# A change to a kernel

A Trainium2 kernel in Tile for eight cores. Each change is traced through the code before it is run; then its result is given, and at the end why.

## The inputs

From the reference program:

~~~python
kernel_name = 'mk_adj_resnorm_d4_adj_r2_037baf'
~~~

The reference program's inputs, by name, type and shape, before any split over the cores:

~~~text
x: bfloat16 [4096, 128]
adj: bfloat16 [4096, 4096]
L0_gnn_d_list: bfloat16 [3, 4096]
L0_gnn_weight: bfloat16 [128, 128]
L0_gnn_filt: bfloat16 [3, 4096]
L0_gnn_bias: bfloat16 [128]
L1_gnn_t: bfloat16 [1]
L1_gnn_alpha: bfloat16 [1]
L1_gnn_W: bfloat16 [128, 128]
L1_gnn_b: bfloat16 [128]
L2_gnn_W1: bfloat16 [128, 128]
L2_gnn_b1: bfloat16 [128]
L2_gnn_W2: bfloat16 [128, 128]
L2_gnn_b2: bfloat16 [128]
L3_gnn_W: bfloat16 [128, 256]
L3_gnn_b: bfloat16 [128]
~~~

## The kernel

This version passes the check below.

~~~python
import concourse.bass as bass
from concourse import mybir
BF = mybir.dt.bfloat16
F32 = mybir.dt.float32
U32 = mybir.dt.uint32
U16 = mybir.dt.uint16
ALU = mybir.AluOpType
AF = mybir.ActivationFunctionType
AX = mybir.AxisListType
C8 = ("core_a", "core_b", "hbm")
G8 = [list(range(8))]
NB = 4
R = 8
def input_shard_spec():
    return {
        "adj": (C8, None),
        "L0_gnn_d_list": (None, C8),
        "L0_gnn_filt": (None, C8),
    }
def kernel(tc, ins, outs):
    nc = tc.nc
    out = outs[0]
    V, S, T, P = nc.vector, nc.scalar, nc.tensor, nc.gpsimd
    with (
        tc.sbuf_pool(name="const", bufs=1) as cp,
        tc.sbuf_pool(name="work", bufs=4) as wp,
        tc.psum_pool(name="ps", bufs=4) as pp,
        tc.psum_pool(name="acc", bufs=2) as ap,
        tc.manual_schedule(),
    ):
        S.preload_act_table_set("natural_log_exp_and_others")
        def ps(shape, dt=F32):
            return pp.tile(shape, dt, name="ps", tag="ps")
        def accA(shape, dt=F32):
            return ap.tile(shape, dt, name="accA", tag="accA")
        def accB(shape, dt=F32):
            return ap.tile(shape, dt, name="accB", tag="accB")
        def acc4():
            return [accA([128, 128]), accA([128, 128]), accB([128, 128]), accB([128, 128])]
        def const(name, shape, dt=BF):
            return cp.tile(shape, dt, name=name)
        A = const("A", [128, R, NB, 512])
        adj = ins["adj"][:, :].rearrange("(p b) c -> p b c", b=NB)
        X0 = const("X0", [128, R, NB, 128])
        xsrc = ins["x"][:, :].rearrange("(r p b) f -> p r b f", r=R, b=NB)
        def load_a(r):
            nc.sync.dma_start(out=A[:, r], in_=adj[:, :, r * 512:(r + 1) * 512])
        def load_x(c):
            nc.sync.dma_start(out=X0[:, 2 * c:2 * c + 2], in_=xsrc[:, 2 * c:2 * c + 2])
        def load(name, shape, src):
            t = const(name, shape)
            nc.sync.dma_start(out=t[:], in_=src)
            return t
        A7 = A[:, R - 1].rearrange("p b c -> p (b c)").rearrange("p (b c) -> p b c", b=NB)
        for c in range(3):
            load_a(2 * c)
            load_a(2 * c + 1)
            load_x(c)
        pid = nc.sync.partition_id()
        load_a(6)
        xloc = load("xloc", [128, NB, 128], ins["x"][bass.ds(pid * 512, 512), :].rearrange("(p b) f -> p b f", b=NB))
        load_x(3)
        W0 = load("W0", [128, 128], ins["L0_gnn_weight"][:, :])
        for hf in range(2):
            nc.sync.dma_start(out=A7[:, 2 * hf:2 * hf + 2], in_=adj[:, 2 * hf:2 * hf + 2, (R - 1) * 512:])
        dl = load("dl", [128, 3, NB], ins["L0_gnn_d_list"][:, :].rearrange("k (p b) -> p k b", b=NB))
        fl = load("fl", [128, 3, NB], ins["L0_gnn_filt"][:, :].rearrange("k (p b) -> p k b", b=NB))
        alc = load("alc", [128, 1], ins["L1_gnn_alpha"][:].partition_broadcast(128))
        W1 = load("W1", [128, 128], ins["L1_gnn_W"][:, :])
        W3 = load("W3", [128, 256], ins["L3_gnn_W"][:, :])
        B0 = const("B0", [128, 129])
        V.memset(B0[:, 128:129], 0.0)
        nc.sync.dma_start(out=B0[:, 0:128], in_=ins["L0_gnn_bias"][:].partition_broadcast(128))
        W2a = load("W2a", [128, 128], ins["L2_gnn_W1"][:, :])
        W2b = load("W2b", [128, 128], ins["L2_gnn_W2"][:, :])
        b1r = load("b1r", [128, 128], ins["L2_gnn_b1"][:].partition_broadcast(128))
        B1 = load("B1", [128, 128], ins["L1_gnn_b"][:].partition_broadcast(128))
        B2 = load("B2", [128, 128], ins["L2_gnn_b2"][:].partition_broadcast(128))
        B3 = load("B3", [128, 128], ins["L3_gnn_b"][:].partition_broadcast(128))
        warm = const("warm", [128, 512])
        V.memset(warm[:], 0.0)
        identf = const("identf", [128, 128], F32)
        P.memset(identf[:], 0.0)
        P.affine_select(out=identf[:], in_=identf[:], compare_op=ALU.not_equal, fill=1.0, base=0,
                        pattern=[[-1, 128]], channel_multiplier=1)
        ident = const("ident", [128, 128])
        V.tensor_copy(ident[:], identf[:])
        ones_f = const("ones_f", [128, 1], F32)
        V.memset(ones_f[:], 1.0)
        avg = const("avg", [128, 128])
        V.memset(avg[:], 2.0 ** -7)
        eps = const("eps", [128, 1], F32)
        V.memset(eps[:], 1e-5)
        for _ in range(8):
            wps = ps([128, 512])
            T.matmul(wps[:], warm[:, 0:128], warm[:], start=True, stop=True)
        X1, X3, ZG = ([const(f"{n}{b}", [128, R, 128]) for b in range(NB)] for n in ("X1", "X3", "ZG"))
        X2a = const("X2a", [128, NB, R, 128])
        X2 = [X2a[:, b] for b in range(NB)]
        XV = [const(f"XV{b}", [128, R, 129]) for b in range(NB)]
        XR = [const(f"XR{b}", [128, R, 129]) for b in range(NB)]
        RT = const("RT", [128, R, 1])
        RA = const("RA", [128, 2, R, 128])
        XF = [const(f"XF{h}", [128, R, 2, 128]) for h in range(2)]
        stat = [const(f"stat{b}", [128, 128]) for b in range(NB)]
        P.memset(RA[:], -0.5)
        hp = const("hp", [128, NB, 4, 32])
        P.memset(hp[:], 0.0)
        P.memset(hp[:, :, :, 4:7], -0.5)
        masks = const("masks", [128, 3, 4], U32)
        for i, m in enumerate((0xFFF, 0xFE0, 0x1F)):
            P.memset(masks[:, i], m)
        iop = const("iop", [128, 1], F32)
        P.iota(iop[:], pattern=[[0, 1]], base=0, channel_multiplier=32, allow_small_or_imprecise_dtypes=True)
        niop = const("niop", [128, 1], F32)
        P.iota(niop[:], pattern=[[0, 1]], base=0, channel_multiplier=-32, allow_small_or_imprecise_dtypes=True)
        ioh = const("ioh", [128, 32, 16])
        P.iota(ioh[:], pattern=[[1, 32], [0, 16]], base=0, channel_multiplier=0, allow_small_or_imprecise_dtypes=True)
        AT = const("AT", [128, 32, 512])
        blocks = [(XV + X1, 2 * NB), (X2 + ZG + [RA], 3 * NB), (XR + X3 + XF + [RT], 3 * NB + 1)]
        cur = {}
        def open_block():
            if cur:
                cur["cm"].__exit__(None, None, None)
            outs_, n = blocks.pop(0)
            cur["cm"] = tc.collective(replica_groups=G8, shared_outs=[t[:] for t in outs_], sems=n)
            cur["cc"] = cur["cm"].__enter__()
            cur["sems"] = list(cur["cc"].sems)
        def send(*pairs):
            sem = cur["sems"].pop()
            for dst, src in pairs:
                cur["cc"].remote_dma_broadcast_einops(dst, src, remote_sem=sem, repeat="R p f -> S p R f")
            cur["cc"].wait_inc(sem, 16 * len(pairs), acquire=[dst for dst, _ in pairs])
        if True:
            open_block()
            def keep_warm(n):
                wps = ps([128, 512])
                for _ in range(n):
                    T.matmul(wps[:], warm[:, 0:128], warm[:], start=True, stop=True)
            acc0 = [accA([128, 256]), accA([128, 256])]
            def mm0(r, hs=(0, 1)):
                for jb in range(NB):
                    for h in hs:
                        T.matmul(acc0[h][:], X0[:, r, jb], AT[:, r * 4 + jb, h * 256:(h + 1) * 256],
                                 start=(r == 0 and jb == 0), stop=(r == 7 and jb == 3))
            sc3 = const("sc3", [128, 3, NB], F32)
            scl = const("scl", [128, NB], F32)
            al = const("al", [128, 1], F32)
            oma = const("oma", [128, 1], F32)
            v = const("v", [128, NB, 129])
            V.memset(v[:, :, 128:129], 1.0)
            E = []
            def code_words(n):
                e = A[:, 2 * n:2 * n + 2].rearrange("p r b c -> p (r b c)").bitcast(F32)
                P.iota(e.bitcast(U32), pattern=[[8, 2], [1, 8], [32, 128]], base=n % 2 * 16, channel_multiplier=0)
                E.append(e)
            for r in range(R - 1):
                for hb in range(2):
                    tp = ps([128, 2, 4, 128], BF)
                    for q in range(2):
                        for b in range(NB):
                            T.transpose(tp[:, q, b], A[:, r, b, bass.ds(2 * hb + q, 128, step=4)], ident[:])
                    dst = AT[:, r * 4 + 2 * hb:r * 4 + 2 * hb + 2, :]
                    src = tp[:].rearrange("p q b c -> p q (b c)")
                    if hb == 0:
                        V.tensor_copy(dst, src)
                    else:
                        S.copy(dst, src)
                if r % 2:
                    code_words(r // 2)
                if r > 0:
                    mm0(r - 1)
            mm0(R - 2)
            for hf in range(2):
                for e in range(2):
                    tp = ps([128, 2, 2, 128], BF)
                    for j in range(2):
                        for q in range(2):
                            T.transpose(tp[:, j, q], A7[:, 2 * hf + q, bass.ds(2 * e + j, 128, step=4)], ident[:])
                    dst = AT[:, 28 + 2 * e:30 + 2 * e, hf * 256:(hf + 1) * 256]
                    src = tp[:].rearrange("p j q c -> p j (q c)")
                    if e == 0:
                        V.tensor_copy(dst, src)
                    else:
                        S.copy(dst, src)
            code_words(3)
            V.tensor_mul(sc3[:], dl[:], dl[:])
            V.tensor_mul(sc3[:], sc3[:], fl[:])
            V.tensor_add(scl[:], sc3[:, 0], sc3[:, 1])
            V.tensor_add(scl[:], scl[:], sc3[:, 2])
            uT0 = const("uT0", [128, NB, 128])
            v_ps = {}
            def w0(b):
                S.copy(uT0[:, b], acc0[b // 2][:, b % 2 * 128:b % 2 * 128 + 128])
                v_ps[b] = ps([128, 128])
                T.matmul(v_ps[b][:], uT0[:, b], W0[:], start=True, stop=True)
            def w0v(b):
                V.tensor_scalar_mul(v[:, b, 0:128], v_ps[b][:], scl[:, b:b + 1])
                send((XV[b][:], v[:, b]))
            rs = const("rs", [128, NB], F32)
            lnr = const("lnr", [128, NB], F32)
            dd = const("dd", [128, NB], F32)
            ddh = const("ddh", [128, 2, NB])
            sqr = const("sqr", [128, NB], F32)
            nhln = const("nhln", [128, NB], F32)
            deg = const("deg", [128, NB], F32)
            dz = const("dz", [128, NB], F32)
            ndz = const("ndz", [128, NB], F32)
            ideg = const("ideg", [128, NB], F32)
            WT1 = const("WT1", [128, 2, 128])
            W3T = const("W3T", [128, 2, 128])
            dB = const("dB", [128, 512], F32)
            def degrees():
                S.activation(lnr[:], rs[:], AF.Ln)
                S.activation(dd[:], lnr[:], AF.Exp, scale=-0.5)
                S.activation(sqr[:], lnr[:], AF.Exp, scale=0.5)
                V.tensor_scalar_mul(nhln[:], lnr[:], -0.5)
                V.tensor_scalar(deg[:], rs[:], al[:, 0:1], oma[:, 0:1], op0=ALU.mult, op1=ALU.add)
                V.tensor_single_scalar(dz[:], deg[:], 0.0, op=ALU.is_equal)
                V.tensor_scalar(ndz[:], dz[:], -1.0, 1.0, op0=ALU.mult, op1=ALU.add)
                V.tensor_add(deg[:], deg[:], dz[:])
                V.reciprocal(ideg[:], deg[:])
                V.tensor_mul(ideg[:], ideg[:], ndz[:])
                V.tensor_copy(ddh[:, 0], dd[:])
                V.tensor_sub(ddh[:, 1], dd[:], ddh[:, 0])
            def prep_w():
                V.tensor_copy(al[:], alc[:])
                V.tensor_scalar(oma[:], al[:], -1.0, 1.0, op0=ALU.mult, op1=ALU.add)
                pt = ps([128, 128], BF)
                T.transpose(pt[:], W1[:], ident[:])
                V.tensor_scalar_mul(WT1[:, 0], pt[:], al[:, 0:1])
                V.tensor_scalar_mul(WT1[:, 1], pt[:], oma[:, 0:1])
                pt = ps([128, 2, 128], BF)
                for h in range(2):
                    T.transpose(pt[:, h], W3[:, h * 128:(h + 1) * 128], ident[:])
                S.copy(W3T[:], pt[:])
            def prep_rows():
                pdb = ps([128, 512])
                for b in range(NB):
                    for i in range(2):
                        T.matmul(pdb[:, b * 128:(b + 1) * 128], ddh[:, i, b:b + 1].broadcast_to([128, 128]), ident[:],
                                 start=(i == 0), stop=(i == 1))
                S.copy(dB[:], pdb[:])
            class Norm:
                def bn(self, t):
                    self.t = t
                    self.st = wp.tile([128, 6], F32, name="st")
                    V.bn_stats(self.st[:], t)
                def aggr(self):
                    self.mv = wp.tile([128, 2], F32, name="mv")
                    V.bn_aggr(self.mv[:], self.st[:])
                def stats(self, t):
                    self.bn(t)
                    self.aggr()
                def ln(self):
                    self.rl = wp.tile([128, 1], F32, name="rl")
                    S.activation(self.rl[:], self.mv[:, 1:2], AF.Ln, bias=eps[:, 0:1])
                def rstd(self, bias=None):
                    self.ln()
                    if bias is None:
                        self.root()
                    else:
                        self.rx = wp.tile([128, 1], F32, name="rx")
                        S.activation(self.rx[:], self.rl[:], AF.Exp, scale=-0.5, bias=bias)
                def root(self):
                    self.rr = wp.tile([128, 1], F32, name="rr")
                    S.activation(self.rr[:], self.rl[:], AF.Exp, scale=-0.5)
                def apply(self, out_, scale=None, eng=V):
                    scale = self.rr if scale is None else scale
                    eng.tensor_scalar(out_, self.t, self.mv[:, 0:1], scale[:, 0:1], op0=ALU.subtract, op1=ALU.mult)
            x1 = const("x1", [128, NB, 128])
            x1T = const("x1T", [128, NB, 128])
            acc1, acc2, acc3 = {}, {}, {}
            def acc_of(accs, b, w=128):
                if b not in accs:
                    accs[b] = (accA if b < 2 else accB)([128, w])
                return accs[b]
            def s1_begin(b):
                a = acc_of(acc1, b, 129)
                T.matmul(a[:], avg[:], B0[:], start=True, stop=False)
                T.matmul(a[:, 0:128], ident[:], xloc[:, b], start=False, stop=False)
            mm0(R - 1, (0,))
            w0(0)
            w0(1)
            mm0(R - 1, (1,))
            w0v(0)
            w0(2)
            w0v(1)
            w0(3)
            w0v(2)
            w0v(3)
            prep_w()
            for b in (2, 3, 0, 1):
                s1_begin(b)
            ev = []
            def at(t, f, *a):
                ev.append((t, len(ev), f, a))
            def flush():
                for _, _, f, a in sorted(ev, key=lambda x: x[:2]):
                    f(*a)
                ev.clear()
            U = 0.58
            def stage(t0, seq, unit, phases):
                fin = {}
                for k, (b, jb) in enumerate(seq):
                    at(t0 + k * U, unit, b, jb)
                    fin[b] = t0 + (k + 1) * U
                for f, *off in phases:
                    for b in range(NB):
                        at(fin[b] + off[max(0, b - NB + len(off))], f, b)
                return fin
            SEQ = ([(0, 0), (1, 0), (0, 1), (1, 1), (0, 2), (2, 0), (0, 3), (1, 2), (1, 3), (2, 1), (2, 2), (2, 3)]
                   + [(3, jb) for jb in range(NB)])
            SEQ3 = ([(0, 0), (1, 0), (0, 1), (1, 1), (2, 0), (2, 1), (0, 2), (1, 2), (0, 3), (1, 3), (2, 2), (2, 3)]
                    + [(3, jb) for jb in range(NB)])
            def t_unit(accs, Xc):
                def unit(b, jb):
                    a = acc_of(accs, b)
                    for r in range(R):
                        T.matmul(a[:], Xc[jb][:, r], AT[:, r * 4 + jb, b * 128:(b + 1) * 128],
                                 start=(jb == 0 and r == 0), stop=(jb == 3 and r == R - 1))
                return unit
            nrm = {}
            uTs, pss, ts_ = {}, {}, {}
            def s1_unit(b, jb):
                for r in range(R):
                    T.matmul(acc1[b][:], AT[:, r * 4 + jb, b * 128:(b + 1) * 128], XV[jb][:, r],
                             start=False, stop=(jb == 3 and r == R - 1))
            def s1_stats(b):
                nrm[b] = Norm()
                nrm[b].stats(acc1[b][:, 0:128])
            def s1_rstd(b):
                nrm[b].rstd()
            def s1_rs(b):
                S.copy(rs[:, b:b + 1], acc1[b][:, 128:129])
            def s1_out(b):
                nrm[b].apply(x1[:, b])
                send((X1[b][:], x1[:, b]))
            def s1_tr(b):
                pt = ps([128, 128], BF)
                T.transpose(pt[:], x1[:, b], ident[:])
                S.copy(x1T[:, b], pt[:])
            t1 = 0.0
            fin = stage(t1, SEQ, s1_unit, [(s1_stats, 0.15), (s1_rstd, 0.6), (s1_rs, 0.65), (s1_out, 1.2), (s1_tr, 2.2)])
            at(fin[3] + 1.7, degrees)
            at(fin[3] + 1.9, open_block)
            x2 = const("x2", [128, NB, 128])
            xd = const("xd", [128, NB, 128])
            x2b = const("x2b", [128, NB, 128], F32)
            xd_d = nc.dram_tensor("xd_d", [4096, 128], BF)
            def s2_u(b):
                uTs[b] = wp.tile([128, 128], BF, name="uT")
                S.copy(uTs[b][:], acc2[b][:])
                pss[b] = ps([128, 128])
                T.matmul(pss[b][:], x1T[:, b], WT1[:, 1], start=True, stop=False)
            def s2_w(b):
                T.matmul(pss[b][:], uTs[b][:], WT1[:, 0], start=False, stop=True)
            def s2_y(b):
                ts_[b] = wp.tile([128, 128], F32, name="y")
                V.scalar_tensor_tensor(ts_[b][:], pss[b][:], ideg[:, b:b + 1], B1[:], op0=ALU.mult, op1=ALU.add)
            def s2_t(b):
                t = wp.tile([128, 128], F32, name="t")
                V.scalar_tensor_tensor(t[:], ts_[b][:], 0.0, x1[:, b], op0=ALU.max, op1=ALU.add)
                ts_[b] = t
            def t_stats(b):
                nrm[b] = Norm()
                nrm[b].stats(ts_[b][:])
            def t_bn(b):
                nrm[b] = Norm()
                nrm[b].bn(ts_[b][:])
            def t_aggr(b):
                nrm[b].aggr()
            def t_ln(b):
                nrm[b].ln()
            def t_exp(b):
                nrm[b].root()
            def s2_rstd(b):
                nrm[b].rstd(bias=nhln[:, b:b + 1])
            def s2_out(b):
                nrm[b].apply(xd[:, b], nrm[b].rx)
                send((X2[b][:], xd[:, b]))
            def s2_x2(b):
                nrm[b].root()
                nrm[b].apply(x2[:, b], eng=P)
                P.tensor_add(x2b[:, b], x2[:, b], B2[:])
            t2 = t1 + 16 * U
            fin = stage(t2, SEQ, t_unit(acc2, X1), [(s2_u, 0.15), (s2_w, 0.95, 0.5), (s2_y, 1.0, 0.7), (s2_t, 1.3, 0.8), (t_stats, 1.6, 0.85), (s2_rstd, 2.0, 2.6, 2.0),
                                                    (s2_out, 2.6, 3.2, 2.6)])
            for b in range(NB):
                at(fin[3] + 3 + b * 0.1, s2_x2, b)
            at(t2 + 6.9 * U, prep_rows)
            zT = const("zT", [128, NB, 128])
            zbs = {}
            def s3_table():
                P.dma_start(out=xd_d[:, :].rearrange("(p n) f -> p (n f)", p=128), in_=X2a[:].rearrange("p b r f -> p (b r f)"))
            def s3_u(b):
                uTs[b] = wp.tile([128, 128], BF, name="uT")
                V.tensor_mul(uTs[b][:], acc3[b][:], dB[:, b * 128:(b + 1) * 128])
                pss[b] = (ps if b < 2 else accA)([128, 256])
                T.matmul(pss[b][:, 0:128], b1r[:], avg[:], start=True, stop=False)
            def s3_w(b):
                T.matmul(pss[b][:, 0:128], W2a[:], uTs[b][:], start=False, stop=True)
            def s3_zb(b):
                zbs[b] = wp.tile([128, 128], F32, name="zb")
                S.copy(zbs[b][:], pss[b][:, 0:128])
            def s3_z(b):
                V.scalar_tensor_tensor(zT[:, b], pss[b][:, 0:128], 0.1, zbs[b][:], op0=ALU.mult, op1=ALU.max)
                send((ZG[b][:], zT[:, b]))
            def s3_sq(b):
                zbs[b] = wp.tile([128, 128], F32, name="zsq")
                S.activation(zbs[b][:], zT[:, b], AF.Square)
            def s3_psq(b):
                T.matmul(pss[b][:, 128:129], zbs[b][:], ones_f[:], start=True, stop=True)
            r1s = {}
            def s3_h1(b):
                q = pss[b][:, 128:129].broadcast_to([128, 4])
                V.tensor_copy(hp[:, b, :, 0], q)
                V.tensor_scalar(hp[:, b, :, 3], q, 2.0 ** -22, 1e-10, op0=ALU.mult, op1=ALU.add)
            def s3_h2(b):
                r1s[b] = wp.tile([128, 4], F32, name="r1")
                V.tensor_sub(r1s[b][:], pss[b][:, 128:129].broadcast_to([128, 4]), hp[:, b, :, 0])
            def s3_h3(b):
                V.tensor_copy(hp[:, b, :, 1], r1s[b][:])
            def s3_h4(b):
                V.tensor_sub(hp[:, b, :, 2], r1s[b][:], hp[:, b, :, 1])
            def s3_tr(b):
                T.transpose(pss[b][:, 192:256].bitcast(BF), hp[:, b].rearrange("p g j -> p (g j)"), ident[:])
            def s3_ra(b):
                S.copy(stat[b][:], pss[b][:, 192:256].bitcast(BF))
                send(*((RA[32 * g + 4:32 * g + 7, b // 2], stat[b][0:3]) for g in (2 * (b % 2), 2 * (b % 2) + 1)))
            order = [(0, 0), (1, 0), (0, 1), (1, 1), (2, 0), (2, 1), (3, 0), (3, 1)]
            gs = {}
            def dist_z(s, cs=range(4)):
                b, h = order[s]
                g = gs.setdefault(s, {})
                for c in cs:
                    g[c] = {"A": accA, "B": accB, "p": ps}[("BBpp" if s == 0 else ("AApp", "ppBB")[s % 2])[c]]([128, 512])
                    for _ in range(1 if c % 2 == 0 and s > 1 else 0):
                        T.matmul(g[c][:], warm[:, 0:128], warm[:], start=True, stop=True)
                    jb, rh = 2 * h + c // 2, c % 2
                    T.matmul(g[c][:], zT[:, b], ZG[jb][:, 4 * rh:4 * rh + 4].rearrange("p r f -> p (r f)"),
                             start=True, stop=False)
            def dist_c(s, cs=range(4)):
                h, g = order[s][1], gs[s]
                for c in cs:
                    k, rh = 32 * c, c % 2
                    T.matmul(g[c][:], stat[order[s][0]][k:k + 32],
                             RA[k:k + 32, h, 4 * rh:4 * rh + 4].rearrange("p r f -> p (r f)"),
                             start=False, stop=True, tile_position=(k, 0))
            def dist_e(s, cs=range(4)):
                b, h = order[s]
                eh = E[(b % 2) * 2 + h].bitcast(BF).rearrange("p (c two) -> p c two", two=2)
                for c in cs:
                    S.copy(eh[:, c * 512:(c + 1) * 512, 1], gs[s][c][:])
            def dist(s):
                dist_z(s)
                dist_c(s)
                dist_e(s)
            t3 = t2 + 16 * U
            fin = stage(t3, SEQ3, t_unit(acc3, X2), [(s3_u, 0.15), (s3_w, 0.8, 0.4), (s3_zb, 1.0, 0.55), (s3_z, 1.3, 0.85), (s3_sq, 1.65, 1.1),
                                                     (s3_psq, 2.1, 1.55), (s3_h1, 2.3, 2.6, 1.65), (s3_h2, 2.4, 2.7, 2.55), (s3_h3, 2.5, 2.8, 2.6),
                                                     (s3_h4, 2.6, 2.9, 2.65), (s3_tr, 3.2, 3.85, 3.03), (s3_ra, 3.4, 4.35, 3.45)])
            t4 = t3 + 16 * U
            at(t4 + 4.1, s3_table)
            at(t4 + 4.2, open_block)
            at(t4 + 0.2, dist_z, 0, (0, 1))
            at(t4 + 0.45, dist_z, 0, (2, 3))
            at(t4 + 1.45, dist_c, 0, (0, 1))
            at(t4 + 1.7, dist_c, 0, (2, 3))
            at(t4 + 1.9, dist_e, 0, (0,))
            at(t4 + 2.0, dist_e, 0, (1,))
            at(t4 + 2.52, dist_e, 0, (2, 3))
            at(t4 + 1.9, dist_z, 1, (0, 1))
            at(t4 + 2.9, dist_z, 1, (2, 3))
            at(t4 + 3.02, dist_c, 1)
            at(t4 + 3.4, dist_e, 1, (0, 1))
            at(t4 + 3.5, dist_e, 1, (2, 3))
            bits = const("bits", [128, NB, 3, 4], U32)
            Sk = const("Sk", [128, NB, 4], F32)
            d2 = const("d2", [128, NB], F32)
            xl = const("xl", [128, NB, 129])
            lob = const("lob", [128, NB, 4])
            hif = const("hif", [128, NB, 4])
            oht = const("oht", [128, NB, 4, 128])
            cand = const("cand", [128, NB, 40], F32)
            top = const("top", [128, NB, 8], F32)
            w4 = const("w4", [128, NB, 4], F32)
            ss = const("ss", [128, NB], F32)
            gat = {}
            lps = {}
            rr24 = const("rr24", [128, 3, 8])
            ncand = [0] * NB
            def biggest(s, lo=0, hi=2048):
                b, h = order[s]
                n = ncand[b]
                V.max(cand[:, b, n:n + 8], E[(b % 2) * 2 + h][:, lo:hi])
                ncand[b] += 8
            def merge(b, between=None):
                V.max(top[:, b], cand[:, b, 0:ncand[b]])
                if between is not None:
                    scaled(between)
                V.tensor_scalar(w4[:, b], top[:, b, 0:4], -2.0, 1e-10, op0=ALU.mult, op1=ALU.max)
                V.tensor_tensor(bits[:, b], top[:, b, 0:4].bitcast(U32).unsqueeze(1).broadcast_to([128, 3, 4]), masks[:],
                                op=ALU.bitwise_and)
            def chain(b, first=True):
                if first:
                    S.activation(w4[:, b], w4[:, b], AF.Ln)
                S.activation(w4[:, b], w4[:, b], AF.Exp, scale=0.5)
                S.activation(Sk[:, b], w4[:, b], AF.Exp, scale=-0.5, accum_out=ss[:, b:b + 1])
                S.activation(ss[:, b:b + 1], ss[:, b:b + 1], AF.Ln, bias=rs[:, b:b + 1])
                S.activation(d2[:, b:b + 1], ss[:, b:b + 1], AF.Exp, scale=-0.5)
            def codes(b, eng):
                for t, i in ((lob, 1), (hif, 2)):
                    if eng is S:
                        S.copy(t[:, b], bits[:, b, i])
                    else:
                        eng.tensor_copy(t[:, b], bits[:, b, i])
            def scaled(b):
                V.tensor_mul(xl[:, b, 128:129], d2[:, b:b + 1], sqr[:, b:b + 1])
                if b == NB - 1:
                    send((RT[:], xl[:, b, 128:129]))
                V.tensor_scalar_mul(xl[:, b, 0:128], x2[:, b], d2[:, b:b + 1])
                if b == NB - 1:
                    send((XR[b][:, :, 0:128], xl[:, b, 0:128]))
                else:
                    send((XR[b][:], xl[:, b]))
            def fetch(b, ks=range(4)):
                for k in ks:
                    gat[b, k] = const(f"gt{b}{k}", [128, 128])
                    P.indirect_dma_start(gat[b, k][:], None, xd_d[:, :],
                                         bass.IndirectOffsetOnAxis(ap=bits[:, b, 0, k:k + 1], axis=0))
            def spread(b):
                lps[b] = ps([128, 512])
                for k in range(4):
                    T.matmul(lps[b][:, k * 128:(k + 1) * 128], lob[:, b, k:k + 1].broadcast_to([128, 128]), ident[:],
                             start=True, stop=True)
            def onehot_sq(b):
                S.activation(oht[:, b].rearrange("p k i -> p (k i)"), lps[b][:], AF.Square, bias=niop[:, 0:1])
            def onehot_relu(b):
                dst = oht[:, b].rearrange("p k i -> p (k i)")
                S.activation(dst, dst, AF.Relu, scale=-1.0, bias=ones_f[:, 0:1])
            def onehot_copy(b):
                t = wp.tile([128, 512], BF, name="lbs")
                S.copy(t[:], lps[b][:])
                lps[b] = t
            def onehot(b):
                V.tensor_scalar(oht[:, b].rearrange("p k i -> p (k i)"), lps[b][:], iop[:, 0:1], None, op0=ALU.is_equal)
            def mm5_unit(b, jb):
                for r in range(R):
                    T.matmul(acc5[b][:], XR[jb][:, r, 0:128], AT[:, r * 4 + jb, b * 128:(b + 1) * 128],
                             start=(jb == 0 and r == 0), stop=False)
            def mm5(jb):
                for b in range(NB):
                    mm5_unit(b, jb)
            at(t4 + 2.5, biggest, 0, 0, 512)
            at(t4 + 3.0, biggest, 0, 512, 1024)
            at(t4 + 3.1, biggest, 0, 1024, 2048)
            at(t4 + 4.4, dist, 2)
            flush()
            dist(3)
            biggest(1, 0, 1024)
            biggest(1, 1024, 2048)
            dist(4)
            biggest(2, 0, 1024)
            biggest(2, 1024, 2048)
            merge(0)
            chain(0)
            codes(0, P)
            fetch(0)
            dist(5)
            biggest(3)
            merge(1)
            chain(1)
            codes(1, P)
            fetch(1)
            dist(6)
            biggest(4)
            scaled(0)
            dist(7)
            biggest(5)
            merge(2, 1)
            codes(2, P)
            fetch(2)
            spread(0)
            spread(1)
            chain(2)
            onehot_sq(0)
            onehot_relu(0)
            acc5 = [accA([128, 128]), accA([128, 128]), accB([128, 128]), accB([128, 128])]
            mm5(0)
            spread(2)
            mm5(1)
            onehot_copy(1)
            onehot_copy(2)
            for b in range(2):
                S.copy(rr24[:, b], XR[b][:, :, 128])
            biggest(6)
            biggest(7, 0, 1024)
            scaled(2)
            biggest(7, 1024, 2048)
            mm5_unit(0, 2)
            merge(3)
            codes(3, P)
            S.activation(w4[:, 3], w4[:, 3], AF.Ln)
            S.copy(rr24[:, 2], XR[2][:, :, 128])
            chain(3, False)
            fetch(3, (0,))
            spread(3)
            onehot(1)
            onehot(2)
            rrv = rr24[:].rearrange("p b r -> p (b r)")
            ohp = ps([128, 16, 24])
            for n in range(12):
                T.matmul(ohp[:, n], oht[:, n // 4, n % 4], rrv, start=True, stop=True)
            Mt = const("Mt", [128, 32, 16])
            V.tensor_tensor(Mt[:], ioh[:], hif[:].rearrange("p b k -> p (b k)").unsqueeze(1).broadcast_to([128, 32, 16]),
                            op=ALU.is_equal)
            M = Mt[:].rearrange("p t n -> p n t")
            onehot_copy(3)
            mm5_unit(1, 2)
            prod = const("prod", [128, 16, 24], F32)
            wlate = const("wlate", [128, 16, 9], F32)
            wsum = const("wsum", [128, 16], F32)
            Ms = const("Ms", [128, 16, 8], F32)
            Skv = Sk[:].rearrange("p b k -> p (b k)")
            V.tensor_mul(prod[:, 0:8], ohp[:, 0:8], M[:, 0:8, 0:24])
            P.tensor_mul(Ms[:], M[:, :, 24:32], Skv.unsqueeze(2).broadcast_to([128, 16, 8]))
            scaled(3)
            fetch(3, (1, 2, 3))
            V.tensor_mul(prod[:, 8:12], ohp[:, 8:12], M[:, 8:12, 0:24])
            onehot(3)
            mm5_unit(2, 2)
            ohq = ps([128, 4, 24])
            for n in range(4):
                T.matmul(ohq[:, n], oht[:, 3, n], rrv, start=True, stop=True)
            V.reduce_sum(wsum[:, 0:12], prod[:, 0:12], axis=AX.X)
            V.tensor_mul(prod[:, 12:16], ohq[:], M[:, 12:16, 0:24])
            V.reduce_sum(wsum[:, 12:16], prod[:, 12:16], axis=AX.X)
            V.tensor_mul(wlate[:, :, 8], wsum[:], Skv)
            ohl = ps([128, 16, 8])
            for n in range(16):
                T.matmul(ohl[:, n], oht[:, n // 4, n % 4], RT[:, :, 0], start=True, stop=True)
            V.tensor_mul(wlate[:, :, 0:8], ohl[:], Ms[:])
            V.reduce_sum(wsum[:], wlate[:], axis=AX.X)
            x3 = const("x3", [128, NB, 128])
            x3T = const("x3T", [128, NB, 128])
            dgs = {}
            def s5_dg(b):
                for k in range(4):
                    n = 4 * b + k
                    dgs[b, k] = wp.tile([128, 128], BF, name="dg", tag=f"dg{k}")
                    if b == 3 and k < 2:
                        P.tensor_scalar_mul(dgs[b, k][:], ident[:], wsum[:, n:n + 1])
                    elif k >= (3 if b in (0, 3) else 2):
                        S.activation(dgs[b, k][:], ident[:], AF.Copy, scale=wsum[:, n:n + 1])
                    else:
                        V.tensor_scalar_mul(dgs[b, k][:], ident[:], wsum[:, n:n + 1])
            def s5_near(b):
                for k in range(4):
                    T.matmul(acc5[b][:], gat[b, k][:], dgs[b, k][:], start=False, stop=(k == 3))
            def s5_u(b):
                uTs[b] = wp.tile([128, 128], BF, name="uT")
                S.copy(uTs[b][:], acc5[b][:])
            def s5_w(b):
                pss[b] = ps([128, 128])
                T.matmul(pss[b][:], uTs[b][:], W2b[:], start=True, stop=True)
            def s5_t(b):
                ts_[b] = wp.tile([128, 128], F32, name="t")
                V.scalar_tensor_tensor(ts_[b][:], pss[b][:], d2[:, b:b + 1], x2b[:, b], op0=ALU.mult, op1=ALU.add)
            def s5_out(b):
                nrm[b].apply(x3[:, b])
                send((X3[b][:], x3[:, b]))
            s5_dg(0)
            mm5_unit(0, 3)
            mm5_unit(1, 3)
            s5_near(0)
            s5_dg(1)
            mm5_unit(3, 2)
            s5_u(0)
            s5_w(0)
            s5_near(1)
            s5_dg(2)
            s5_u(1)
            s5_dg(3)
            mm5_unit(2, 3)
            s5_t(0)
            t_bn(0)
            s5_w(1)
            s5_near(2)
            t_aggr(0)
            s5_t(1)
            t_ln(0)
            mm5_unit(3, 3)
            t_bn(1)
            s5_u(2)
            t_exp(0)
            s5_w(2)
            s5_near(3)
            s5_out(0)
            t_aggr(1)
            s5_t(2)
            t_ln(1)
            s5_u(3)
            t_exp(1)
            t_bn(2)
            s5_w(3)
            keep_warm(1)
            t_aggr(2)
            s5_out(1)
            t_ln(2)
            s5_t(3)
            t_exp(2)
            t_bn(3)
            s5_out(2)
            t_aggr(3)
            t_ln(3)
            t_exp(3)
            s5_out(3)
            keep_warm(1)
            x4 = const("x4", [128, NB, 128])
            outv = out[:, :].rearrange("(r p h q) f -> h p r q f", r=R, h=2, q=2)
            acc6 = {}
            def s6_tr(b):
                pt = ps([128, 128], BF)
                T.transpose(pt[:], x3[:, b], ident[:])
                S.copy(x3T[:, b], pt[:])
            def s6_u(b):
                uTs[b] = wp.tile([128, 128], BF, name="uT")
                S.copy(uTs[b][:], acc6[b][:])
                pss[b] = ps([128, 128])
                T.matmul(pss[b][:], avg[:], B3[:], start=True, stop=False)
                T.matmul(pss[b][:], x3T[:, b], W3T[:, 0], start=False, stop=False)
            def s6_w(b):
                T.matmul(pss[b][:], uTs[b][:], W3T[:, 1], start=False, stop=True)
            def s6_t(b):
                ts_[b] = wp.tile([128, 128], F32, name="t")
                V.scalar_tensor_tensor(ts_[b][:], pss[b][:], 0.0, x3[:, b], op0=ALU.max, op1=ALU.add)
            def s6_out(b):
                h, q = b // 2, b % 2
                nrm[b].apply(x4[:, b])
                send((XF[h][:, :, q], x4[:, b]))
                if b == 1:
                    nc.sync.dma_start(out=outv[0][:, 0:4], in_=XF[0][:, 0:4])
                elif b == 3:
                    S.dma_start(out=outv[0][:, 4:8], in_=XF[0][:, 4:8])
                    nc.sync.dma_start(out=outv[1], in_=XF[1][:])
            SEQ6 = [(0, 0), (1, 0), (2, 0), (0, 1), (1, 1), (0, 2), (1, 2), (0, 3), (1, 3)] + [(2, jb) for jb in range(1, NB)] + [(3, jb) for jb in range(NB)]
            stage(0, SEQ6, t_unit(acc6, X3), [(s6_u, 0.15), (s6_w, 0.7, 0.5, 0.5), (s6_t, 1.0, 1.0, 0.8), (t_stats, 1.4), (s1_rstd, 1.8, 1.9, 1.8), (s6_out, 2.4, 2.5, 2.4)])
            for b in range(NB):
                at((2 * b + 2.9) * U, s6_tr, b)
            flush()
            cur["cm"].__exit__(None, None, None)
~~~

## The check

Each version is built for the chip and then run in the instruction-level simulator with its race detector on. The run must end, and the outputs must be finite and agree with the reference within bounds. A version can fail by a data race, a semaphore race, a deadlock, NaN or inf, wrong values, a read of memory that it has not written, or a refusal by the build. The simulator fills memory that was never written with NaN and refuses most reads of bytes that still belong to an earlier tile. Tile gives a tile its slot at its first write; tiles of one tag take their slots in the order in which the code first writes them, while other ready work may be reordered; a deadlock over slots is found when the kernel is built.

## Change 1, to the kernel above

~~~diff
--- before.py
+++ after.py
@@ -72,7 +72,9 @@
         V.memset(B0[:, 128:129], 0.0)
         nc.sync.dma_start(out=B0[:, 0:128], in_=ins["L0_gnn_bias"][:].partition_broadcast(128))
         W2a = load("W2a", [128, 128], ins["L2_gnn_W1"][:, :])
-        W2b = load("W2b", [128, 128], ins["L2_gnn_W2"][:, :])
+        WG = const("WG", [128, 256])
+        W2b = WG[:, 0:128]
+        nc.sync.dma_start(out=W2b, in_=ins["L2_gnn_W2"][:, :])
         b1r = load("b1r", [128, 128], ins["L2_gnn_b1"][:].partition_broadcast(128))
         B1 = load("B1", [128, 128], ins["L1_gnn_b"][:].partition_broadcast(128))
         B2 = load("B2", [128, 128], ins["L2_gnn_b2"][:].partition_broadcast(128))
@@ -89,6 +91,8 @@
         V.memset(ones_f[:], 1.0)
         avg = const("avg", [128, 128])
         V.memset(avg[:], 2.0 ** -7)
+        cen = const("cen", [128, 128])
+        V.tensor_sub(cen[:], ident[:], avg[:])
         eps = const("eps", [128, 1], F32)
         V.memset(eps[:], 1e-5)
         for _ in range(8):
@@ -234,6 +238,24 @@
                 for h in range(2):
                     T.transpose(pt[:, h], W3[:, h * 128:(h + 1) * 128], ident[:])
                 S.copy(W3T[:], pt[:])
+            CWf = const("CWf", [128, 128], F32)
+            CW = const("CW", [128, 128])
+            W2bT = const("W2bT", [128, 128], F32)
+            B2T = const("B2T", [128, 128])
+            def prep_tail():
+                pt = ps([128, 2, 128], BF)
+                T.transpose(pt[:, 0], W2b, ident[:])
+                T.transpose(pt[:, 1], B2[:], ident[:])
+                S.copy(W2bT[:], pt[:, 0])
+                S.copy(B2T[:], pt[:, 1])
+                pc = ps([128, 128])
+                T.matmul(pc[:], cen[:], W3T[:, 1], start=True, stop=True)
+                V.tensor_copy(CWf[:], pc[:])
+                V.tensor_copy(CW[:], pc[:])
+            def prep_g():
+                pg = ps([128, 128])
+                T.matmul(pg[:], W2bT[:], CWf[:], start=True, stop=True)
+                S.copy(WG[:, 128:256], pg[:])
             def prep_rows():
                 pdb = ps([128, 512])
                 for b in range(NB):
@@ -292,6 +314,7 @@
             prep_w()
             for b in (2, 3, 0, 1):
                 s1_begin(b)
+            prep_tail()
             ev = []
             def at(t, f, *a):
                 ev.append((t, len(ev), f, a))
@@ -460,6 +483,7 @@
             fin = stage(t3, SEQ3, t_unit(acc3, X2), [(s3_u, 0.15), (s3_w, 0.8, 0.4), (s3_zb, 1.0, 0.55), (s3_z, 1.3, 0.85), (s3_sq, 1.65, 1.1),
                                                      (s3_psq, 2.1, 1.55), (s3_h1, 2.3, 2.6, 1.65), (s3_h2, 2.4, 2.7, 2.55), (s3_h3, 2.5, 2.8, 2.6),
                                                      (s3_h4, 2.6, 2.9, 2.65), (s3_tr, 3.2, 3.85, 3.03), (s3_ra, 3.4, 4.35, 3.45)])
+            at(t3 - 0.05, prep_g)
             t4 = t3 + 16 * U
             at(t4 + 4.1, s3_table)
             at(t4 + 4.2, open_block)
@@ -618,6 +642,12 @@
             M = Mt[:].rearrange("p t n -> p n t")
             onehot_copy(3)
             mm5_unit(1, 2)
+            x2T = const("x2T", [128, NB, 128])
+            XC = const("XC", [128, NB, 128], F32)
+            xps = ps([128, NB, 128], BF)
+            for b in range(NB):
+                T.transpose(xps[:, b], x2[:, b], ident[:])
+            S.copy(x2T[:], xps[:])
             prod = const("prod", [128, 16, 24], F32)
             wlate = const("wlate", [128, 16, 9], F32)
             wsum = const("wsum", [128, 16], F32)
@@ -640,10 +670,17 @@
             ohl = ps([128, 16, 8])
             for n in range(16):
                 T.matmul(ohl[:, n], oht[:, n // 4, n % 4], RT[:, :, 0], start=True, stop=True)
+            xcp = ps([128, NB, 128])
+            for b in range(NB):
+                T.matmul(xcp[:, b], x2T[:, b], CW[:], start=True, stop=False)
+                T.matmul(xcp[:, b], B2T[:], CW[:], start=False, stop=True)
+            S.copy(XC[:], xcp[:])
             V.tensor_mul(wlate[:, :, 0:8], ohl[:], Ms[:])
             V.reduce_sum(wsum[:], wlate[:], axis=AX.X)
             x3 = const("x3", [128, NB, 128])
             x3T = const("x3T", [128, NB, 128])
+            y3 = const("y3", [128, NB, 128])
+            ys = {}
             dgs = {}
             def s5_dg(b):
                 for k in range(4):
@@ -662,14 +699,17 @@
                 uTs[b] = wp.tile([128, 128], BF, name="uT")
                 S.copy(uTs[b][:], acc5[b][:])
             def s5_w(b):
-                pss[b] = ps([128, 128])
-                T.matmul(pss[b][:], uTs[b][:], W2b[:], start=True, stop=True)
+                pss[b] = ps([128, 256])
+                T.matmul(pss[b][:], uTs[b][:], WG[:], start=True, stop=True)
             def s5_t(b):
                 ts_[b] = wp.tile([128, 128], F32, name="t")
-                V.scalar_tensor_tensor(ts_[b][:], pss[b][:], d2[:, b:b + 1], x2b[:, b], op0=ALU.mult, op1=ALU.add)
+                V.scalar_tensor_tensor(ts_[b][:], pss[b][:, 0:128], d2[:, b:b + 1], x2b[:, b], op0=ALU.mult, op1=ALU.add)
+            def s5_y(b):
+                ys[b] = wp.tile([128, 128], F32, name="y")
+                V.scalar_tensor_tensor(ys[b][:], pss[b][:, 128:256], d2[:, b:b + 1], XC[:, b], op0=ALU.mult, op1=ALU.add)
             def s5_out(b):
-                nrm[b].apply(x3[:, b])
-                send((X3[b][:], x3[:, b]))
+                V.tensor_scalar_mul(y3[:, b], ys[b][:], nrm[b].rr[:, 0:1])
+                send((X3[b][:], y3[:, b]))
             s5_dg(0)
             mm5_unit(0, 3)
             mm5_unit(1, 3)
@@ -685,6 +725,7 @@
             mm5_unit(2, 3)
             s5_t(0)
             t_bn(0)
+            s5_y(0)
             s5_w(1)
             s5_near(2)
             t_aggr(0)
@@ -692,6 +733,7 @@
             t_ln(0)
             mm5_unit(3, 3)
             t_bn(1)
+            s5_y(1)
             s5_u(2)
             t_exp(0)
             s5_w(2)
@@ -703,6 +745,7 @@
             s5_u(3)
             t_exp(1)
             t_bn(2)
+            s5_y(2)
             s5_w(3)
             keep_warm(1)
             t_aggr(2)
@@ -711,6 +754,7 @@
             s5_t(3)
             t_exp(2)
             t_bn(3)
+            s5_y(3)
             s5_out(2)
             t_aggr(3)
             t_ln(3)
@@ -720,33 +764,61 @@
             x4 = const("x4", [128, NB, 128])
             outv = out[:, :].rearrange("(r p h q) f -> h p r q f", r=R, h=2, q=2)
             acc6 = {}
+            xr = {}
+            def halves(t):
+                return t.rearrange("p (q x c) -> p x q c", q=2, x=2)
+            def rows6(t, b):
+                return t[:, b * 128:(b + 1) * 128] if b < 2 else halves(t[:, 256:512])[:, b - 2]
+            def s6_x3(b):
+                nrm[b].apply(x3[:, b])
+            def s6_begin(b):
+                T.matmul(acc_of(acc6, b)[:], avg[:], B3[:], start=True, stop=False)
+            def s6_unit(b, jb):
+                if b not in acc6:
+                    s6_begin(b)
+                for r in range(R):
+                    T.matmul(acc6[b][:], rows6(AT[:, r * 4 + jb], b), X3[jb][:, r],
+                             start=False, stop=(jb == 3 and r == R - 1))
             def s6_tr(b):
                 pt = ps([128, 128], BF)
                 T.transpose(pt[:], x3[:, b], ident[:])
                 S.copy(x3T[:, b], pt[:])
-            def s6_u(b):
-                uTs[b] = wp.tile([128, 128], BF, name="uT")
-                S.copy(uTs[b][:], acc6[b][:])
-                pss[b] = ps([128, 128])
-                T.matmul(pss[b][:], avg[:], B3[:], start=True, stop=False)
-                T.matmul(pss[b][:], x3T[:, b], W3T[:, 0], start=False, stop=False)
-            def s6_w(b):
-                T.matmul(pss[b][:], uTs[b][:], W3T[:, 1], start=False, stop=True)
+            x3Tv = x3T[:].rearrange("p b c -> p (b c)")
+            def s6_own(b):
+                T.matmul(acc6[b][:], rows6(x3Tv, b), W3T[:, 0], start=False, stop=False)
+            def s6_res(b):
+                if b < 2:
+                    xr[b] = x3[:, b]
+                else:
+                    pt = ps([128, 128], BF)
+                    T.transpose(pt[:], rows6(x3Tv, b), ident[:])
+                    t = wp.tile([128, 128], BF, name="xr")
+                    S.copy(t[:], pt[:])
+                    xr[b] = t[:]
             def s6_t(b):
                 ts_[b] = wp.tile([128, 128], F32, name="t")
-                V.scalar_tensor_tensor(ts_[b][:], pss[b][:], 0.0, x3[:, b], op0=ALU.max, op1=ALU.add)
+                V.scalar_tensor_tensor(ts_[b][:], acc6[b][:], 0.0, xr[b], op0=ALU.max, op1=ALU.add)
             def s6_out(b):
-                h, q = b // 2, b % 2
                 nrm[b].apply(x4[:, b])
-                send((XF[h][:, :, q], x4[:, b]))
-                if b == 1:
-                    nc.sync.dma_start(out=outv[0][:, 0:4], in_=XF[0][:, 0:4])
-                elif b == 3:
-                    S.dma_start(out=outv[0][:, 4:8], in_=XF[0][:, 4:8])
-                    nc.sync.dma_start(out=outv[1], in_=XF[1][:])
+                if b < 2:
+                    send((XF[0][:, :, b], x4[:, b]))
+                    if b == 1:
+                        nc.sync.dma_start(out=outv[0][:, 0:6], in_=XF[0][:, 0:6])
+                else:
+                    lo = (b - 2) * 64
+                    send(*((XF[1][lo:lo + 64, :, q], x4[q * 64:q * 64 + 64, b]) for q in range(2)))
+                    if b == 3:
+                        S.dma_start(out=outv[0][:, 6:8], in_=XF[0][:, 6:8])
+                        S.dma_start(out=outv[1][0:64], in_=XF[1][0:64])
+                        nc.sync.dma_start(out=outv[1][64:128], in_=XF[1][64:128])
+            for b in range(NB):
+                s6_x3(b)
             SEQ6 = [(0, 0), (1, 0), (2, 0), (0, 1), (1, 1), (0, 2), (1, 2), (0, 3), (1, 3)] + [(2, jb) for jb in range(1, NB)] + [(3, jb) for jb in range(NB)]
-            stage(0, SEQ6, t_unit(acc6, X3), [(s6_u, 0.15), (s6_w, 0.7, 0.5, 0.5), (s6_t, 1.0, 1.0, 0.8), (t_stats, 1.4), (s1_rstd, 1.8, 1.9, 1.8), (s6_out, 2.4, 2.5, 2.4)])
+            stage(0, SEQ6, s6_unit, [(s6_t, 0.3), (t_stats, 0.7), (s1_rstd, 1.1), (s6_out, 1.7)])
             for b in range(NB):
-                at((2 * b + 2.9) * U, s6_tr, b)
+                at((3.1 + b) * U, s6_tr, b)
+            for b, k in ((0, 6), (1, 6), (2, 9), (3, 13)):
+                at((k + 0.1) * U, s6_own, b)
+                at((k + 0.2) * U, s6_res, b)
             flush()
             cur["cm"].__exit__(None, None, None)
~~~

### Trace

1. Hunks in order.
- `W2b` becomes the left half of a new `WG` [128,256] bf16.
- `cen` = `ident` − `avg`.
- `prep_tail` (two `ps` tiles) fills `W2bT`, `B2T`, `CWf`, `CW`. `prep_g` (one `ps` tile) fills `WG[:, 128:256]`. They are called after `s1_begin` and at `t3 - 0.05`.
- `xps` and `xcp` (`ps`) give `x2T` and `XC`.
- Stage 5: `pss[b]` widens to [128,256], `s5_y` is added, and `y3` is sent through `X3` instead of `x3`.
- Stage 6: accumulators hold rows by features. Blocks 2 and 3 are regrouped by `rows6`, with a new tag `xr`. `XF[1]` is sent by partition halves and the output DMAs are re-split.

2. Does the algebra of the early projection hold? `matmul` gives lhsT.T @ rhs, and `cen` is symmetric, so `CW` = (I − 1/128)·`W3T[:, 1]`. `prep_g` has lhsT `W2bT`, so the result is W2·CW. In stage 5 `uTs[b]` is features by rows, so columns 128:256 of `pss[b]` are u·W2·CW. `XC` = x2·CW + B2·CW, because `B2T.T` is the row-broadcast `B2`. Hence `ys` = t·CW, which is (t − mean)·W3T1, and multiplying by `rr` gives normalised x3 times W3T1. The entries 127/128 and −1/128 of `cen` are exact in bf16. The remaining rounding, of `CW`, `WG[:, 128:256]` and `y3`, is of ordinary bf16 size. The values agree.

3. Operand rules there. `T.transpose(pt[:, 0], W2b, ident[:])` is bf16 in and bf16 out. `prep_g` has both operands fp32, like the existing `zbs`/`ones_f` pair. `pg` and `pc` use 512 bytes, `xps` 1024 and `xcp` 2048, each within one 2 KiB bank. `pss[b]` with 256 fp32 is 1024 bytes. VectorE takes one PSUM input per instruction in `s5_y`.

4. Do four groups in the bank of `xcp` damage one another? The Trainium skill on PSUM says that a `first_mm` clears bits over the bank, not data. For each b the two matmuls are adjacent: start, then stop. Block b is complete before b+1 clears bits, so no partial sum is overwritten.

5. Who writes the new names before reading? `W2b` comes by DMA into `WG[:, 0:128]`. `W3T` is copied in `prep_w`, called before `prep_tail`. `WG[:, 128:256]` is copied by `prep_g` inside the first `flush()`, long before `s5_w(0)`. `x2` for every b is written by `s2_x2` in that flush. `d2[:, 3]` comes from `chain(3, False)`, and `XC` is copied before `s5_dg(0)`. All are covered.

6. Can the `ps` slots, four in number, lock? Late order: `lps[2]`, `lps[3]`, `ohp`, `xps`, `ohq`, `ohl`, `xcp`, `pss[0]`... For `ohq` the tile four earlier is `lps[2]`, read by `onehot_copy(2)`. For `ohl` it is `lps[3]`, read by `onehot_copy(3)`. For `xcp` it is `ohp`, whose last reader is `V.tensor_mul(prod[:, 8:12], ...)`, printed above. For `pss[0]` it is `xps`, read by `S.copy(x2T[:], xps[:])`. For `pss[1]` it is `ohq`, for `pss[2]` `ohl`, and for `pss[3]` `xcp`, all with readers earlier in the text. The longer hold of `pss[b]` ends at `s5_y(b)`, which stands before later reuse. At `prep_g`, stage 2 blocks 0 to 2 have finished `s2_y` (block 2 at fin + 1.0, about t3 − 1.3), so slots are free. No cycle forms.

7. Work-pool tags. `ys` has four tiles on tag `y`, each a fresh slot after stage 2's readers. `s6_x3(b)` reads `ts_[b]`, `mv` and `rr` from stage 5. Each tag has four slots and all four reads are issued before `s6_t`, `t_stats` and `s1_rstd` allocate successors. The old tiles are still held when read.

8. Does the stage-6 product keep its meaning? `acc6[b]` = avg·B3 (the bias row) + sum over jb, r of AT block transposed times received `X3[jb][:, r]` + x3·W3T0. The orientation is rows by features, so `s6_t` can apply ReLU and add a residual directly.

9. Event order. `SEQ6` indices: block 0 units at 0, 3, 5, 7; block 1 at 1, 4, 6, 8; block 2 at 2, 9, 10, 11; block 3 at 12 to 15. `s6_own` comes at 6.1, 6.1, 9.1, 13.1 in units of U: after each start and before each stop at 7, 8, 11, 15. `s6_tr` runs at 3.1, 4.1, 5.1, 6.1, so both `x3T[:, 2]` and `x3T[:, 3]` exist at 9.1. `s6_res(3)` at 13.2 precedes `s6_t(3)` at 16U + 0.3. `s6_begin` has start=True once and the units start=False, so no accumulation is cut.

10. Row regrouping. Columns 256:512 split as (q x c) with c = 64. For b = 2, x = 0: output rows q·64 + c are node block 2+q, partition c. For b = 3, x = 1: partition 64 + c. `s6_res` transposes the same columns of `x3Tv`, so residual rows match. The send maps `x4[q*64:q*64+64, b]` to `XF[1][lo:lo+64, :, q]` with lo 0 or 64, agreeing with `(r p h q)`. The four half-sends cover XF[1] exactly.

11. Are strided operands legal? `rows6` gives [128, 2, 64], steps 128 and 1, as stationary operand and as transpose input. Dim 0 steps one row, and the later steps stay inside the 512-element row of AT. The Trainium skill on SBUF describes operands as a start address with step/count pairs, so the hardware form fits: 128 columns. The builder's shape check for a three-dimensional transpose input is not visible, so this stays the residual risk.

12. Semaphores of the third block: 4 (XR) + 1 (RT) + 4 (X3) + 4 (XF) = 13 = 3·NB + 1. The two-pair send waits for `16 * len(pairs)` = 32, as the RA send does. `XF[1][0:64]` is acquired by block 2's send and [64:128] by block 3's, before their DMAs. `outv[0]` is covered by 0:6 and 6:8.

13. Space: new constants add about 256+256+512+256+512+256+1024+2048+1024 bytes and `xr` 1024, some 7 KiB. The large buffers (A and AT 32768 each, received arrays about 60 KiB, the rest) come to about 194,000 bytes, so about 201,000 against about 212,800.

14. Weighing: no unordered pair, lock or misplaced row was found. The riskiest new access is the three-dimensional `rows6` operand. Its layout is closed by `send(*((XF[1][lo:lo+64, :, q], ...` and its legality by the step/count form. The forecast is a pass, with a build refusal as the main alternative.

Verdict before the run: it passes the check (chance of passing: 77 in 100).

### Result

The version was refused by the build.

~~~text
AssertionError: matmul: the stationary operand (lhsT) lowers to [[16384, 128], [128, 2], [1, 64]], which must be a [K, M] pattern with exactly one free dimension (got 3 dims including the partition dim); slice or rearrange lhsT so its free dims merge (the compiler back end: "RHS AP can only have one free dimension")
~~~

## Trying a fix

The message refuses a stationary operand of [[16384, 128], [128, 2], [1, 64]]. The 16384 is one row of `AT`, 32 times 512 elements; the rest is what `halves` makes of columns 256:512: two runs of 64, 128 apart. They cannot merge. The first such call is `s6_unit(2, 0)`, through `rows6`, which change 1 added. Step 11 allowed this form and looked only to the transpose. `s6_own` passes the same form as lhsT, and `s6_res` transposes it. A repair can supply 128 columns with one step, holding 64 rows of each q. Taking every second column does so: column 2j + x is q = j // 64, partition 2(j % 64) + x. Curing it in `halves` mends all three uses and keeps the half-sends; the output DMAs must then place even and odd partitions.

~~~diff
--- before.py
+++ after.py
@@ -764,8 +764,9 @@
             x4 = const("x4", [128, NB, 128])
             outv = out[:, :].rearrange("(r p h q) f -> h p r q f", r=R, h=2, q=2)
+            outx = out[:, :].rearrange("(r c x h q) f -> h x c r q f", r=R, x=2, h=2, q=2)
             acc6 = {}
             xr = {}
             def halves(t):
-                return t.rearrange("p (q x c) -> p x q c", q=2, x=2)
+                return t.rearrange("p (c x) -> p x c", x=2)
             def rows6(t, b):
                 return t[:, b * 128:(b + 1) * 128] if b < 2 else halves(t[:, 256:512])[:, b - 2]
@@ -810,6 +811,6 @@
                     if b == 3:
                         S.dma_start(out=outv[0][:, 6:8], in_=XF[0][:, 6:8])
-                        S.dma_start(out=outv[1][0:64], in_=XF[1][0:64])
-                        nc.sync.dma_start(out=outv[1][64:128], in_=XF[1][64:128])
+                        S.dma_start(out=outx[1][0], in_=XF[1][0:64])
+                        nc.sync.dma_start(out=outx[1][1], in_=XF[1][64:128])
             for b in range(NB):
                 s6_x3(b)
~~~

Blocks 2 and 3 now have one free dimension of step 2 and count 128, like the step-4 input of the early transposes. Residual and own-row operands use the same `rows6`, so rows agree. `XF[1][64x + c]` holds partition 2c + x, which `outx[1][x]` writes back. No tile, semaphore or byte is added. The remaining risks are a fault in lines the build had not reached, chiefly the sends from partitions 64:128, and the longer rearrangement; both look smaller than the cure. Chance of passing: 80 in 100.

The patched version passed the check.

The pass confirms that one step of 2 over 128 columns is accepted and that the changed rows reach the right places; it was not run on a chip. The patch cures the fault and keeps the half-sends. It gives up contiguous partition halves for even and odd ones. In the first cause, "looked only to the transpose" is inexact: step 11 named the stationary operand too, but doubted only the transpose input. The transpose use was not tested alone.

## Why change 1 failed

The deciding rule is the builder's: the free dimensions of lhsT must merge into one. Two dimensions merge only where the outer step equals the inner step times its count, and 1·64 is not 128. Before the change, stage 6 passed `AT[:, r * 4 + jb, b * 128:(b + 1) * 128]` as the moving operand, a plain slice of 128 adjacent columns, so no such question arose.

On a chip. The build refuses this version, so no program exists and nothing reaches a chip.

The trace in hindsight. Step 11 went wrong: "The Trainium skill on SBUF describes operands as a start address with step/count pairs, so the hardware form fits: 128 columns." It took the general SBUF operand form as settling the stationary operand of `T.matmul`. The page cited there lists TensorE's stationary operand among the reads measured with a later step, but that tells where the chip reads, not what the builder accepts. Step 11 also misnamed "the 512-element row of AT": 512 elements is the slice `AT[:, t]`, while the partition row has 16384; this does not change the outcome. It then put the doubt only on "a three-dimensional transpose input", although the `T.matmul` calls in `s6_unit` and `s6_own` carry the same pattern.

The printed code offered a warning: the stationary operands of the version before, such as `AT[:, r * 4 + jb, b * 128:(b + 1) * 128]` in `s1_unit` or `ddh[:, i, b:b + 1].broadcast_to([128, 128])`, have one free dimension. The early transposes even show a strided one, `bass.ds(2 * hb + q, 128, step=4)`. `rows6` was the first that does not merge to one. Step 14 named this access as the riskiest, yet closed its legality with step 11's inference.

Steps 6 and 9, and the 7 KiB of new constants and `xr` in step 13, recount correctly. Step 10's row mapping holds for the version it traced. The patched version replaces its halves of partitions by even and odd partitions and changes the two output DMAs of `XF[1]` to match.

To carry over. When a change regroups a matmul's stationary operand through `rearrange`, write out its [step, count] list and check that the free dimensions merge into one. That an SBUF operand may have several step/count pairs does not show that lhsT may.
